# A change to a kernel

A Trainium2 kernel in Tile for eight cores. Each change is traced through the code before it is run; then its result is given, and at the end why.

## The reference

~~~python
import numpy as np
import jax
import jax.numpy as jnp
def _softmax(x, axis=-1):
    return jax.nn.softmax(x, axis=axis)
def _gelu(x):
    return jax.nn.gelu(x, approximate=True)
def _silu(x):
    return jax.nn.silu(x)
def _sigmoid(x):
    return jax.nn.sigmoid(x)
def _layernorm(x, axis=-1, eps=1e-05):
    m = jnp.mean(x, axis=axis, keepdims=True)
    v = jnp.var(x, axis=axis, keepdims=True)
    return (x - m) / jnp.sqrt(v + eps)
def _scatter_add(tgt, idx, src, axis=0):
    return tgt.at[idx].add(src)
def _segment_sum(src, seg, n):
    return jax.ops.segment_sum(src, seg, n)
kernel_name = 'mk_prb_d1_jaxref_r8_0e9f28'
def setup_float32(seed: int=0):
    np.random.seed(seed)
    _w = jnp.asarray
    def _L0_attn_setup():
        import jax, jax.numpy as jnp
        import numpy as np
        N_EMBD = 128
        N_HEAD = 16
        HEAD_DIM = N_EMBD // N_HEAD
        LATENT_DIM = N_EMBD // 2
        B, T = (4, 256)
        key = jax.random.key(0)
        ks = jax.random.split(key, 5)
        def init(k, fan_in, fan_out):
            bound = 1.0 / np.sqrt(fan_in)
            return jax.random.uniform(k, (fan_in, fan_out), jnp.float32, -bound, bound)
        return {'x': jax.random.normal(ks[0], (B, T, N_EMBD), jnp.float32), 'Wc_down': init(ks[1], N_EMBD, LATENT_DIM), 'Wq_up': init(ks[2], LATENT_DIM, N_EMBD), 'Wkv_up': init(ks[3], LATENT_DIM, 2 * HEAD_DIM), 'Wc_proj': init(ks[4], N_EMBD, N_EMBD)}
    _L0_attn_in = _L0_attn_setup()
    def _L0_ffn_setup():
        import jax, jax.numpy as jnp
        import numpy as np
        B, S, D = (2, 256, 128)
        E, K, DFF = (8, 2, 4 * 128)
        EPS_GATE = 1e-08
        EPS_LN = 1e-05
        key = jax.random.key(0)
        ks = jax.random.split(key, 4)
        scaled = lambda k, shape, fan: jax.random.normal(k, shape, jnp.float32) / np.sqrt(fan).astype(np.float32)
        return {'x': jax.random.normal(ks[0], (B, S, D), jnp.float32), 'Wg': scaled(ks[1], (D, E), D), 'bg': jnp.zeros((E,), jnp.float32), 'W1': scaled(ks[2], (E, D, DFF), D), 'b1': jnp.zeros((E, DFF), jnp.float32), 'W2': scaled(ks[3], (E, DFF, D), DFF), 'b2': jnp.zeros((E, D), jnp.float32), 'gamma': jnp.ones((D,), jnp.float32), 'beta': jnp.zeros((D,), jnp.float32)}
    _L0_ffn_in = _L0_ffn_setup()
    _d = {'L0_attn_x': _L0_attn_in['x'], 'L0_attn_Wc_down': _L0_attn_in['Wc_down'], 'L0_attn_Wq_up': _L0_attn_in['Wq_up'], 'L0_attn_Wkv_up': _L0_attn_in['Wkv_up'], 'L0_attn_Wc_proj': _L0_attn_in['Wc_proj'], 'L0_ffn_Wg': _L0_ffn_in['Wg'], 'L0_ffn_bg': _L0_ffn_in['bg'], 'L0_ffn_W1': _L0_ffn_in['W1'], 'L0_ffn_b1': _L0_ffn_in['b1'], 'L0_ffn_W2': _L0_ffn_in['W2'], 'L0_ffn_b2': _L0_ffn_in['b2'], 'L0_ffn_gamma': _L0_ffn_in['gamma'], 'L0_ffn_beta': _L0_ffn_in['beta']}
    _x0 = _d['L0_attn_x']
    _d['L0_attn_x'] = jax.random.normal(jax.random.fold_in(jax.random.key(0), 1), (16, 512, 128), dtype=_x0.dtype)
    del _x0
    return _d
def reference_float32(L0_attn_x, L0_attn_Wc_down, L0_attn_Wq_up, L0_attn_Wkv_up, L0_attn_Wc_proj, L0_ffn_Wg, L0_ffn_bg, L0_ffn_W1, L0_ffn_b1, L0_ffn_W2, L0_ffn_b2, L0_ffn_gamma, L0_ffn_beta):
    def _L0_attn_ref(x, Wc_down, Wq_up, Wkv_up, Wc_proj):
        import jax, jax.numpy as jnp
        import numpy as np
        N_EMBD = 128
        N_HEAD = 16
        HEAD_DIM = N_EMBD // N_HEAD
        LATENT_DIM = N_EMBD // 2
        B, T = (4, 256)
        Bsz, Tlen, C = x.shape
        latent = x @ Wc_down
        q = (latent @ Wq_up).reshape(Bsz, Tlen, N_HEAD, HEAD_DIM)
        kv = latent @ Wkv_up
        k, v = (kv[..., :HEAD_DIM], kv[..., HEAD_DIM:])
        scale = 1.0 / np.sqrt(HEAD_DIM)
        att = jnp.einsum('bthd,bsd->bhts', q, k) * scale
        causal = jnp.tril(jnp.ones((Tlen, Tlen), dtype=bool))
        att = jnp.where(causal[None, None], att, -jnp.inf)
        att = jax.nn.softmax(att, axis=-1)
        y = jnp.einsum('bhts,bsd->bthd', att, v).reshape(Bsz, Tlen, C)
        return y @ Wc_proj
    def _L0_ffn_ref(x, Wg, bg, W1, b1, W2, b2, gamma, beta):
        import jax, jax.numpy as jnp
        import numpy as np
        B, S, D = (2, 256, 128)
        E, K, DFF = (8, 2, 4 * 128)
        EPS_GATE = 1e-08
        EPS_LN = 1e-05
        b, s, d = x.shape
        xf = x.reshape(-1, d)
        T = xf.shape[0]
        num_experts = Wg.shape[1]
        logits = xf @ Wg + bg
        w = jax.nn.softmax(logits, axis=-1)
        top_w, top_idx = jax.lax.top_k(w, K)
        top_w = top_w / (top_w.sum(axis=-1, keepdims=True) + EPS_GATE)
        cw = jnp.zeros((T, num_experts), xf.dtype).at[jnp.arange(T)[:, None], top_idx].add(top_w)
        out = jnp.zeros_like(xf)
        for e in range(num_experts):
            h = jax.nn.gelu(xf @ W1[e] + b1[e], approximate=False)
            y = h @ W2[e] + b2[e]
            out = out + cw[:, e:e + 1] * y
        mu = out.mean(axis=-1, keepdims=True)
        var = out.var(axis=-1, keepdims=True)
        out = (out - mu) / jnp.sqrt(var + EPS_LN) * gamma + beta
        return out.reshape(b, s, d)
    x = L0_attn_x
    xn = _layernorm(x, axis=-1)
    x = x + _L0_attn_ref(xn, L0_attn_Wc_down, L0_attn_Wq_up, L0_attn_Wkv_up, L0_attn_Wc_proj) + _L0_ffn_ref(xn, L0_ffn_Wg, L0_ffn_bg, L0_ffn_W1, L0_ffn_b1, L0_ffn_W2, L0_ffn_b2, L0_ffn_gamma, L0_ffn_beta)
    return x
_drawn_inputs = setup_float32
def setup_float32(seed=0):
    import zlib
    import numpy as np
    out = dict(_drawn_inputs(seed))
    spreads = {'L0_ffn_bg': (0.0, 0.435),
     'L0_ffn_b1': (0.0, 0.8),
     'L0_ffn_b2': (0.0, 0.605),
     'L0_ffn_gamma': (1.0, 0.6),
     'L0_ffn_beta': (0.0, 0.8)}
    factors = {'L0_attn_Wc_down': 3.915,
     'L0_attn_Wq_up': 8.0,
     'L0_attn_Wkv_up': 3.992,
     'L0_attn_Wc_proj': 3.981}
    for name, (base, spread) in spreads.items():
        noise = np.random.default_rng([zlib.crc32(name.encode()), seed]).standard_normal(out[name].shape)
        drawn = base * np.exp(spread * noise) if base else spread * noise
        out[name] = jnp.asarray(drawn.astype(out[name].dtype))
    for name, factor in factors.items():
        out[name] = (out[name] * factor).astype(out[name].dtype)
    return out
def setup_inputs():
    return {k: jnp.asarray(v).astype(jnp.bfloat16) for k, v in setup_float32(0).items()}
def reference(**inputs):
    out = reference_float32(**{k: v.astype(jnp.float32) for k, v in inputs.items()})
    return jax.tree.map(lambda v: v.astype(jnp.bfloat16), out)
~~~

## The kernel

This version passes the check below. Parts that the changes do not touch are left out, as marked.

~~~python
import numpy as np
import ml_dtypes
import concourse.bass as bass
import concourse.tile as tile
from concourse import mybir
F32 = mybir.dt.float32
BF = mybir.dt.bfloat16
F16 = mybir.dt.float16
ACTF = mybir.ActivationFunctionType
ALU = mybir.AluOpType
AX = mybir.AxisListType
NB = 2
# ... lines 13 to 18 stand in the diff
MANUAL = {mybir.EngineType.PE, mybir.EngineType.Activation, mybir.EngineType.DVE}
def _consts(nc):
    ident = np.eye(128, dtype=np.float16)
    p = np.arange(128)
    r = np.arange(32)
    em = np.zeros((128, 4, 128), np.float32)
    for a in range(4):
# ... lines 26 to 36 stand in the diff
    wx = np.zeros((4, 8, 128), np.float32)
    for a in range(4):
        ind[a] = np.tile(t // 32 == a, 8)
        dm[p % 32 == 28 + a, :] = np.where(t // 32 > a, -BIG, 0.0)[None, :]
        wx[a, 0:2, p % 32 == 28 + a] = BIG
        for i in range(3):
            wx[a, 2 + 2 * i:4 + 2 * i, p % 32 == 24 + i] = -1.0
# ... lines 44 to 58 stand in the diff
            tc.psum_pool(name="ps", bufs=1) as ps:
        x_sb = ap.tile([128, NTB, 128], BF, name="x_sb")
        xv = x_d.rearrange("b (i p) c -> p (b i) c", p=128)
        for h in range(4):
            (nc.sync if h % 2 == 0 else nc.scalar).dma_start(out=x_sb[:, 2 * h:2 * h + 2, :], in_=xv[:, 2 * h:2 * h + 2, :])
# ... lines 64 to 70 stand in the diff
        nc.scalar.activation(out=warm[:], in_=warm[:], func=ACTF.Gelu)
        def load(name, shape, dt, src):
            t = wp.tile(shape, dt, name=name)
            nc.sync.dma_start(out=t[:], in_=src)
# ... lines 75 to 83 stand in the diff
        latT = ap.tile([68, NB, 512], F16, name="latT")
        nc.sync.dma_start(out=latT[64:68].rearrange("p b t -> p (b t)"), in_=d_ind[:, :])
        wall = wp.tile([68, 8, 4, 32], BF, name="wall")
        nc.gpsimd.memset(wall[0:64], 0.0)
        nc.sync.dma_start(out=wall[64:68].rearrange("p x j r -> p x (j r)"), in_=d_wx[:, :].rearrange("p (x r) -> p x r", x=8))
        wqv = wq[:].rearrange("p (j i d) -> p j i d", j=4, i=4)
        nc.gpsimd.tensor_copy(out=wall[0:64, 0, :, 0:24].rearrange("p j (i d) -> p j i d", i=3), in_=wqv[:, :, 0:3, :])
        nc.gpsimd.tensor_copy(out=wall[0:64, 1, :, 0:8], in_=wqv[:, :, 3, :])
# ... lines 92 to 108 stand in the diff
        m_all = ap.tile([128, NTB, 160], F16, name="m_all")
        nc.gpsimd.memset(m_all[:], 0.0)
        vaug = ap.tile([128, NTB, 16], F16, name="vaug")
        nc.gpsimd.memset(vaug[:], 1.0)
        with tc.manual_schedule(engines=MANUAL):
            def rstd_of(var_ap, n, tag):
                t = kp.tile([128, n], F32, tag="ve" + tag, name="ve" + tag)
                nc.vector.tensor_scalar(out=t[:], in0=var_ap, scalar1=1e-5, scalar2=None, op0=ALU.add)
                r = kp.tile([128, n], F32, tag="rs" + tag, name="rs" + tag)
                nc.gpsimd.tensor_tensor(out=r[:], in0=t[:], in1=pm[:, 14:15].broadcast_to([128, n]), op=ALU.pow)
                return r
            xn = ap.tile([128, NTB, 128], F16, name="xn")
            xT = ap.tile([128, NTB, 128], F16, name="xT")
            qx = ap.tile([128, 2, NB, 512], F16, name="qx")
            km = ap.tile([128, NB, 3, 512], F16, name="km")
            kd = ap.tile([128, NB, 3, 512], F16, name="kd")
            wav = wall[:].rearrange("p x j r -> p x (j r)")
            stats = []
            def big():
                return ps.tile([128, 2, 512], F32, tag="a", bufs=2, name="big")
            for b in range(NB):
                st = kp.tile([128, 4, 6], F32, tag="st")
                mv = kp.tile([128, 4, 2], F32, tag="mv")
                for i in range(4):
                    nc.vector.bn_stats(out=st[:, i, :], in_=x_sb[:, 4 * b + i, :])
                for i in range(4):
                    nc.vector.bn_aggr(out=mv[:, i, :], in_=st[:, i, :])
# ... lines 136 to 138 left out
                tp = ps.tile([128, 4, 128], F16, tag="sm", bufs=1, name="tp")
# ... lines 140 to 145 left out
                lp = ps.tile([64, 512], F32, tag="sm", bufs=1, name="lp")
# ... lines 147 to 157 left out
                vp = ps.tile([128, 4, 8], F32, tag="sm", bufs=1, name="vp")
# ... lines 159 to 176 left out
            b1h = ap.tile([32, 128], F16, name="b1h")
            b1T = ap.tile([128, 32], F32, name="b1T")
            def b1_job():
                nc.vector.tensor_copy(out=b1h[:], in_=b1r[:])
                b1p = ps.tile([128, 32], F16, tag="sm", bufs=1, name="b1p")
                nc.tensor.transpose(out=b1p[:], in_=b1h[:], identity=ident[0:32, 0:32])
                nc.vector.tensor_copy(out=b1T[:], in_=b1p[:])
# ... lines 184 to 186 left out
            ixf = ap.tile([128, NTB, 2], F32, name="ixf")
            pe8 = ap.tile([128, NTB, 8], F32, name="pe8")
            th = ap.tile([128, NTB, 8], F32, name="th")
            sm = ap.tile([128, NTB], F32, name="sm")
# ... lines 191 to 201 stand in the diff
                for t in range(NTB):
                    nc.tensor.matmul(gp[:, t, :], lhsT=xT[:, t, :], rhs=wg[:], start=(t == 0), stop=(t == NTB - 1),
                                     skip_group_check=True)
                nc.vector.tensor_tensor(out=lg[:], in0=gp[:], in1=bgb[:, None, :].broadcast_to([128, NTB, 8]), op=ALU.add)
            gate_steps.append(gate_0)
# ... lines 207 to 209 left out
            gate_steps.append(gate_1)
            def gate_2():
                nc.vector.tensor_copy(out=ixf[:], in_=ix8[:, :, 0:2])
            gate_steps.append(gate_2)
            def gate_3():
                nc.vector.tensor_tensor(out=pe8[:], in0=mx8[:], in1=mx8[:, :, 0:1].broadcast_to([128, NTB, 8]), op=ALU.subtract)
            gate_steps.append(gate_3)
            def gate_4():
                nc.scalar.activation(out=th[:], in_=pe8[:], func=ACTF.Tanh, scale=0.5)
            gate_steps.append(gate_4)
            def gate_5():
                nc.vector.tensor_scalar(out=pe8[:], in0=th[:], scalar1=-1.0, scalar2=1.0, op0=ALU.mult, op1=ALU.add)
            gate_steps.append(gate_5)
            def gate_6():
                nc.vector.reciprocal(out=pe8[:], in_=pe8[:])
            gate_steps.append(gate_6)
            def gate_7():
                nc.vector.scalar_tensor_tensor(out=pe8[:], in0=th[:], scalar=1.0, in1=pe8[:], op0=ALU.add, op1=ALU.mult)
            gate_steps.append(gate_7)
            def gate_8():
                nc.vector.tensor_reduce(out=sm[:], in_=pe8[:], axis=AX.X, op=ALU.add)
            gate_steps.append(gate_8)
            def gate_9():
                nc.vector.reciprocal(out=rsm[:], in_=sm[:])
            gate_steps.append(gate_9)
            def gate_10():
                nc.vector.tensor_tensor(out=w12[:], in0=pe8[:, :, 0:2], in1=rsm[:, :, None].broadcast_to([128, NTB, 2]), op=ALU.mult)
            gate_steps.append(gate_10)
            def gate_11():
                nc.vector.tensor_reduce(out=den[:], in_=w12[:], axis=AX.X, op=ALU.add)
            gate_steps.append(gate_11)
            def gate_12():
                nc.vector.tensor_scalar(out=den[:], in0=den[:], scalar1=1e-8, scalar2=None, op0=ALU.add)
            gate_steps.append(gate_12)
            def gate_13():
                nc.vector.reciprocal(out=den[:], in_=den[:])
            gate_steps.append(gate_13)
# ... lines 247 to 276 stand in the diff
            tq = proj(0, (0, 1))
            nc.scalar.copy(out=qx[:, :, 0, :], in_=tq[:])
# ... lines 279 to 284 left out
            tk = proj(0, (4, 6))
            nc.scalar.copy(out=km[:, 0, 1:3, :], in_=tk[:])
# ... lines 287 to 327 stand in the diff
                    nc.vector.bn_stats(out=st[:, t, :], in_=acc[:, t, :])
                for t in range(NTB):
                    nc.vector.bn_aggr(out=mv[:, t, :], in_=st[:, t, :])
                rs = rstd_of(mv[:, :, 1], NTB, "f")
                for t in range(NTB):
                    nc.vector.tensor_scalar(out=acc[:, t, :], in0=acc[:, t, :], scalar1=mv[:, t, 0:1],
                                            scalar2=rs[:, t:t + 1], op0=ALU.subtract, op1=ALU.mult)
                nc.gpsimd.tensor_tensor(out=acc[:], in0=acc[:], in1=gam[:, None, :].broadcast_to([128, NTB, 128]), op=ALU.mult)
                nc.gpsimd.tensor_tensor(out=acc[:], in0=acc[:], in1=xb[:], op=ALU.add)
            osb = [ap.tile([128, NB, 128], BF, name=f"osb{n}") for n in range(NT)]
            every = [ap.tile([128, 8, NB, 128], BF, name=f"every{n}") for n in range(NT)]
            out_v = out.rearrange("(r b) (i p) c -> i p r b c", r=8, p=128)
            n_out = [0] * NT
            yT_all = ap.tile([128, NTB, 128], F16, name="yT_all")
# ... lines 342 to 390 left out
                mp = ps.tile([128, 2, 128], F16, tag="sm", bufs=1, name="mp")
# ... lines 392 to 396 left out
            def s2_parts(b, tb, sb, J0, q2, P):
# ... lines 398 to 414 left out
                def fin():
                    nc.scalar.activation(out=P[:, sb, 4 * J0:4 * J0 + 8, :].rearrange("p (j i) t -> p j i t", j=2), in_=ts, func=ACTF.Exp,
                                         scale=float(1.0 / np.sqrt(8.0)))
# ... lines 418 to 422 left out
            def fin_a(b, tb, ya):
                rl = kp.tile([128, 16], F32, tag="rl", name="rl")
                nc.vector.reciprocal(out=rl[:], in_=ya[:, :, 8])
                yn = kp.tile([128, 16, 8], F16, tag="yn", name="yn")
                nc.vector.tensor_tensor(out=yn[:], in0=ya[:, :, 0:8], in1=rl[:, :, None].broadcast_to([128, 16, 8]), op=ALU.mult)
                return yn
            def fin_b(b, tb, yn):
                yt_p = ps.tile([128, 128], F16, tag="sm", bufs=1, name="yt_p")
                nc.tensor.transpose(out=yt_p[:], in_=yn[:].rearrange("p a b -> p (a b)"), identity=ident[:])
                nc.vector.tensor_copy(out=yT_all[:, 4 * b + tb, :], in_=yt_p[:])
            def out_job(g):
                op = ps.tile([128, 128], F32, tag="sm", bufs=1, name="op")
                nc.tensor.matmul(op[:], lhsT=yT_all[:, g, :], rhs=wpj[:], start=True, stop=True)
                b, tb = divmod(g, NT)
                nc.vector.tensor_tensor(out=osb[tb][:, b, :], in0=op[:], in1=acc[:, g, :], op=ALU.add)
                n_out[tb] += 1
                if n_out[tb] == NB:
                    cc.remote_dma_broadcast_einops(every[tb][:].rearrange("p r b c -> p r (b c)"), osb[tb][:].rearrange("p b c -> p (b c)"),
                                                   remote_sem=cc.sems[tb], repeat="R p f -> S p R f")
# ... lines 442 to 456 stand in the diff
                for n, (b, tb) in enumerate(steps):
                    for i0 in {3: (0, 3, 1, 2), 2: (0, 3, 1, 2), 1: (0, 2), 0: (0,)}[tb]:
                        for J0 in (0, 2):
# ... lines 460 to 468 stand in the diff
                pvq = list(range(len(steps)))
                fin_pending, outs_q = [], []
                mq = list(range(len(steps)))
                b1_parts = list(finish_b1_steps)
                sm_free = 0.0
                norm_at = None
                def use(pe, eng, durs, bufs, ready=0.0):
                    idx = sorted(range(len(bufs)), key=lambda i: bufs[i])[:len(durs)]
                    st = max(T["PE"], ready, bufs[idx[-1]])
                    T["PE"] = st + pe
                    for i, d in zip(idx, durs):
                        T[eng] = max(T[eng], T["PE"] + 0.1) + d
                        bufs[i] = T[eng] + 0.1
                    return T[eng]
                while s1q or hq or yq or s2q or pvq or fin_pending or outs_q or norm_at is None:
                    pe = T["PE"]
                    d1, d2 = sorted(D)[:2]
                    a1 = min(A)
                    cand = []
                    s2_ok = bool(s2q) and s2q[0][0] in q2_at and not hq and s2q[0][0] <= pvq[0] + 1
# ... lines 489 to 499 stand in the diff
                        cand.append((max(pe, s1_end[mq[0]], sm_free), -1.0, "m"))
                    if pvq and pvq[0] in ex_end:
                        cand.append((max(pe, ex_end[pvq[0]], sm_free), -2.0, "pv"))
                    if fin_pending:
# ... lines 504 to 511 stand in the diff
                        x1 = x2 = None
                        if s1q and s2_ok and max(d2, s2_at) <= max(pe, st) + 0.35:
                            x1, x2 = s1q[0], s2q[0]
                            if x1[2] == x2[2]:
                                if len(s2q) > 1 and s2q[1][:2] == x2[:2]:
                                    x2 = s2q[1]
                                elif len(s1q) > 1 and s1q[1][:2] == x1[:2]:
                                    x1 = s1q[1]
                        elif name == "s1":
# ... lines 521 to 524 left out
                        if x1:
                            b, tb = steps[x1[0]]
                            while b == 1 and b1_parts:
# ... lines 528 to 539 left out
                        if x1:
                            dd = 0.6 if steps[x1[0]][1] != 2 else 0.47
                            e = use(pt, "DVE", (dd, dd), D)
# ... lines 543 to 546 left out
                            if b1_parts and T["DVE"] > 2.0:
                                b1_parts.pop(0)()
                                T["PE"] += 0.5
                                T["DVE"] = max(T["DVE"], T["PE"]) + 1.0
                        if x2:
                            e = use(pt, "ACT", (0.92,), A, q2_at[x2[0]]) + 0.1
                            s2_left[x2[0]] -= 1
# ... lines 554 to 569 stand in the diff
                        q2s[n] = m_job(*steps[n])
                        T["PE"] = st + 0.2
                        T["DVE"] = max(T["DVE"], T["PE"] + 0.1) + 0.25
                        sm_free = q2_at[n] = T["DVE"] + 0.1
                    elif name == "pv":
                        n = pvq.pop(0)
                        b, tb = steps[n]
                        ya = ps.tile([128, 16, 9], F32, tag="sm", bufs=1, name="ya")
                        for sb in range(tb + 1):
                            pv_job(b, tb, sb, Ps[n], ya)
                        T["PE"] = st + 0.1 + 0.45 * (tb + 1)
                        yn = fin_a(b, tb, ya)
                        T["DVE"] = max(T["DVE"], T["PE"] + 0.1) + 0.45
                        sm_free = T["DVE"] + 0.1
                        fin_pending.append((T["DVE"] + 0.1, b, tb, yn))
                    elif name == "fin":
                        _, b, tb, yn = fin_pending.pop(0)
# ... lines 587 to 591 left out
                    elif name == "out":
                        _, g = outs_q.pop(0)
# ... lines 594 to 597 left out
            with tc.collective(replica_groups=[list(range(8))], shared_outs=[e[:] for e in every], sems=NT) as cc:
                nc.gpsimd.tensor_tensor(out=xb[:], in0=x_sb[:], in1=bet[:, None, :].broadcast_to([128, NTB, 128]), op=ALU.add)
                schedule()
~~~

## The check

Each version is built for the chip and then run in the instruction-level simulator with its race detector on. The run must end, and the outputs must be finite and agree with the reference within bounds. A version can fail by a data race, a semaphore race, a deadlock, NaN or inf, wrong values, a read of memory that it has not written, or a refusal by the build. The simulator fills memory that was never written with NaN and refuses most reads of bytes that still belong to an earlier tile. Tile gives a tile its slot at its first write; tiles of one tag take their slots in the order in which the code first writes them, while other ready work may be reordered; a deadlock over slots is found when the kernel is built.

## Change 1, to the kernel above

~~~diff
--- before.py
+++ after.py
@@ -13,6 +13,7 @@
 NT = 4
 NTB = NB * NT
 NE = 8
+NT256 = 15
 def input_shard_spec():
     return {"L0_attn_x": (("core_a", "core_b", "hbm"), None, None)}
 BIG = 59904.0
@@ -26,11 +27,16 @@
         em[p, a, 32 * a + p % 32] = 1.0
     tri1 = np.where(r[None, :] > (p % 32)[:, None], -1e30, 0.0)
     tri2 = np.where(r[None, :] < (p % 32)[:, None], -1e30, 0.0)
-    big = np.concatenate([em.reshape(128, -1), tri1, tri2], 1)
-    pm = np.zeros((128, 16), np.float32)
-    pm[:, 6:14] = np.arange(8)[None, :]
-    pm[:, 14] = -0.5
-    pm[:, 15] = np.e
+    pm = np.zeros((128, 112), np.float32)
+    pm[:, 0:8] = np.arange(8)
+    pm[:, 8] = -0.5
+    pm[:, 16:24] = 256.0 * np.arange(8)
+    pm[:, 24:88] = 256.0 * np.tril(np.ones((8, 8)), -1).reshape(1, 64)
+    pm[:, 88:112] = 256.0 * np.arange(24)
+    low = np.triu(np.ones((128, 128)), 1)
+    iota = np.tile(np.arange(NT256 * 8, dtype=np.float16), (128, 1))
+    tok = (p[:, None] + 128 * np.arange(8)[None, :]).astype(np.float16)
+    big = np.concatenate([em.reshape(128, -1), tri1, tri2, low], 1)
     t = np.arange(128)
     ind = np.zeros((4, 1024), np.float16)
     dm = np.zeros((128, 128), np.float16)
@@ -44,15 +50,16 @@
             for c in range(4):
                 if a > c:
                     wx[a, 3 + 2 * i, p % 32 == 28 + c] = -BIG
-    return (nc.inline_tensor(np.concatenate([ident, dm], 1), name="c_ih"),
+    return (nc.inline_tensor(np.concatenate([ident, dm, iota, tok], 1), name="c_ih"),
             nc.inline_tensor(big.astype(ml_dtypes.bfloat16), name="c_big"),
             nc.inline_tensor(pm, name="c_pm"),
             nc.inline_tensor(ind, name="c_ind"),
-            nc.inline_tensor(wx.astype(ml_dtypes.bfloat16).reshape(4, 1024), name="c_wx"))
+            nc.inline_tensor(wx.astype(ml_dtypes.bfloat16).reshape(4, 1024), name="c_wx"),
+            nc.inline_tensor(np.ones((1, 1024), np.float16), name="c_one"))
 def kernel(tc, ins, outs):
     nc = tc.nc
     out = outs[0]
-    d_ih, d_big, d_pm, d_ind, d_wx = _consts(nc)
+    d_ih, d_big, d_pm, d_ind, d_wx, d_one = _consts(nc)
     x_d = ins["L0_attn_x"]
     with tc.sbuf_pool(name="w", bufs=1) as wp, tc.sbuf_pool(name="act", bufs=1) as ap, \
             tc.sbuf_pool(name="work", bufs=3) as kp, tc.sbuf_pool(name="pp", bufs=2) as pp, \
@@ -64,7 +71,7 @@
         wz = wp.tile([128, 512], BF, name="wz")
         nc.vector.memset(wz[:], 0.0)
         wps = ps.tile([128, 512], F32, tag="sm", bufs=1, name="wps")
-        for i in range(10):
+        for i in range(12):
             nc.tensor.matmul(wps[:], lhsT=wz[:, 0:128], rhs=wz[:], start=True, stop=True)
         warm = wp.tile([128, 1], F32, name="warm")
         nc.vector.memset(warm[:], 0.0)
@@ -75,9 +82,9 @@
             return t
         def row_bc(name, n):
             return ins[name].rearrange("(o e) -> o e", o=1).broadcast_to([128, n])
-        pm = load("pm", [128, 16], F32, d_pm[:, :])
-        cih = load("cih", [128, 2, 128], F16, d_ih[:, :].rearrange("p (a b) -> p a b", a=2))
-        ident, dm = cih[:, 0], cih[:, 1]
+        pm = load("pm", [128, 112], F32, d_pm[:, :])
+        cih = load("cih", [128, 384], F16, d_ih[:, :])
+        ident, dm, iota, tok = cih[:, 0:128], cih[:, 128:256], cih[:, 256:376], cih[:, 376:384]
         wc = load("wc", [128, 64], BF, ins["L0_attn_Wc_down"][:, :])
         wkv = load("wkv", [64, 16], BF, ins["L0_attn_Wkv_up"][:, :])
         wq = load("wq", [64, 128], BF, ins["L0_attn_Wq_up"][:, :])
@@ -92,17 +99,27 @@
         for i in range(3):
             for v in range(2):
                 nc.gpsimd.tensor_copy(out=wall[0:64, 2 + 2 * i + v, :, 8 * i:8 * i + 8], in_=wkv[:, None, 0:8].broadcast_to([64, 4, 8]))
-        cbig = load("cbig", [128, 576], BF, d_big[:, :])
+        cbig = load("cbig", [128, 704], BF, d_big[:, :])
         em = cbig[:, 0:512].rearrange("p (a t) -> p a t", a=4)
-        tri1, tri2 = cbig[:, 512:544], cbig[:, 544:576]
-        b1r = load("b1r", [32, 128], BF, ins["L0_ffn_b1"].rearrange("e (k p) -> (e k) p", p=128))
+        tri1, tri2, low = cbig[:, 512:544], cbig[:, 544:576], cbig[:, 576:704]
         wg = load("wg", [128, 8], BF, ins["L0_ffn_Wg"][:, :])
         bgb = load("bgb", [128, 8], BF, row_bc("L0_ffn_bg", 8))
-        w1s, w2s = [], []
-        for q in range(4):
-            w1s.append(load(f"w1_{q}", [128, 2, 512], BF, ins["L0_ffn_W1"][2 * q:2 * q + 2].rearrange("e c f -> c e f")))
-            w2s.append(load(f"w2_{q}", [128, 2, 4, 128], BF, ins["L0_ffn_W2"][2 * q:2 * q + 2].rearrange("e (k p) c -> p e k c", p=128)))
+        w1 = wp.tile([128, NE, 512], BF, name="w1")
+        w1b = wp.tile([128, NE, 512], BF, name="w1b")
+        w1h = wp.tile([128, NE, 512], F16, name="w1h")
+        w2 = wp.tile([128, NE, 4, 128], BF, name="w2")
+        nc.gpsimd.memset(w1b[96:128], 0.0)
+        for q in range(2):
+            e4 = slice(4 * q, 4 * q + 4)
+            nc.sync.dma_start(out=w1[0:127, e4], in_=ins["L0_ffn_W1"][e4, 0:127].rearrange("e c f -> c e f"))
+            nc.sync.dma_start(out=w1[127:128, e4], in_=ins["L0_ffn_b1"][e4].rearrange("(o e) f -> o e f", o=1))
+            nc.sync.dma_start(out=w1b[0:127, e4], in_=ins["L0_ffn_W1"][e4, 127:128].rearrange("e o f -> o e f").broadcast_to([127, 4, 512]))
+        for q in range(2):
+            e4 = slice(4 * q, 4 * q + 4)
+            nc.sync.dma_start(out=w2[:, e4], in_=ins["L0_ffn_W2"][e4].rearrange("e (k p) c -> p e k c", p=128))
         b2 = load("b2", [8, 128], BF, ins["L0_ffn_b2"][:, :])
+        ones = wp.tile([128, 128], BF, name="ones")
+        nc.gpsimd.memset(ones[:], 1.0)
         wpj = load("wpj", [128, 128], BF, ins["L0_attn_Wc_proj"][:, :])
         gam = load("gam", [128, 128], BF, row_bc("L0_ffn_gamma", 128))
         bet = load("bet", [128, 128], BF, row_bc("L0_ffn_beta", 128))
@@ -191,11 +208,37 @@
             rsm = ap.tile([128, NTB], F32, name="rsm")
             w12 = ap.tile([128, NTB, 2], F32, name="w12")
             den = ap.tile([128, NTB], F32, name="den")
-            cw = ap.tile([128, NTB, 8], F32, name="cw")
-            oh = ap.tile([128, NTB, 8], F32, name="oh")
-            io8 = pm[:, None, 6:14].broadcast_to([128, NTB, 8])
-            cwh = ap.tile([128, NTB, 8], F16, name="cwh")
-            cwT = ap.tile([8, NTB, 128], F16, name="cwT")
+            U16 = mybir.dt.uint16
+            I32 = mybir.dt.int32
+            o12 = ap.tile([128, 2, NTB, 8], BF, name="o12")
+            mm = ap.tile([128, NTB, 8], BF, name="mm")
+            rks = ap.tile([128, NTB + 1, 8], F32, name="rks")
+            c64 = ap.tile([128, 8, 8], F32, name="c64")
+            tl = ap.tile([128, 8], F32, name="tl")
+            base = ap.tile([128, 8], F32, name="base")
+            cums = ap.tile([128, 8], F32, name="cums")
+            c24 = ap.tile([1, NT256, 8], F32, name="c24")
+            enf = ap.tile([1, NT256], F32, name="enf")
+            eni = ap.tile([1, NT256], I32, name="eni")
+            rb = ap.tile([128, NTB, 8], F32, name="rb")
+            pr = ap.tile([128, 2, NTB, 8], F32, name="pr")
+            pos = ap.tile([128, 16], F32, name="pos")
+            posi = ap.tile([128, 16], I32, name="posi")
+            hli = ap.tile([128, 3, 16], I32, name="hli")
+            hl = ap.tile([128, 3, 16], F16, name="hl")
+            oa = ap.tile([128, 16, 32], F16, name="oa")
+            ob = ap.tile([128, 16, 120], F16, name="ob")
+            tix = ap.tile([128, 240], U16, name="tix")
+            cix = ap.tile([128, 132], U16, name="cix")
+            nc.gpsimd.memset(cix[:], 0)
+            las = ap.tile([32, 120], F16, name="las")
+            selc = ap.tile([128, 8, 8, 16], F16, name="selc")
+            nc.gpsimd.tensor_copy(out=selc[:], in_=ident.rearrange("p (c r) -> p c r", c=8)[:, :, None, :].broadcast_to([128, 8, 8, 16]))
+            xg = ap.tile([128, NT256, 256], F16, name="xg")
+            ysl = ap.tile([128, NT256 + 1, 256], F16, name="ysl")
+            nc.gpsimd.memset(ysl[:, NT256], 0.0)
+            yg = ap.tile([128, 2064], F16, name="yg")
+            held = {}
             gate_steps = []
             def gate_0():
                 gp = ps.tile([128, NTB, 8], F32, tag="sm", bufs=1, name="gp")
@@ -247,30 +290,97 @@
             def gate_14():
                 nc.vector.tensor_tensor(out=w12[:], in0=w12[:], in1=den[:, :, None].broadcast_to([128, NTB, 2]), op=ALU.mult)
             gate_steps.append(gate_14)
-            def gate_15():
-                nc.vector.tensor_tensor(out=cw[:], in0=ixf[:, :, 0:1].broadcast_to([128, NTB, 8]), in1=io8, op=ALU.is_equal)
-            gate_steps.append(gate_15)
-            def gate_16():
-                nc.vector.tensor_tensor(out=cw[:], in0=cw[:], in1=w12[:, :, 0:1].broadcast_to([128, NTB, 8]), op=ALU.mult)
-            gate_steps.append(gate_16)
-            def gate_17():
-                nc.vector.tensor_tensor(out=oh[:], in0=ixf[:, :, 1:2].broadcast_to([128, NTB, 8]), in1=io8, op=ALU.is_equal)
-            gate_steps.append(gate_17)
-            def gate_18():
-                nc.vector.tensor_tensor(out=oh[:], in0=oh[:], in1=w12[:, :, 1:2].broadcast_to([128, NTB, 8]), op=ALU.mult)
-            gate_steps.append(gate_18)
-            def gate_19():
-                nc.vector.tensor_tensor(out=cw[:], in0=cw[:], in1=oh[:], op=ALU.add)
-            gate_steps.append(gate_19)
-            def gate_20():
-                nc.vector.tensor_copy(out=cwh[:], in_=cw[:])
-            gate_steps.append(gate_20)
-            def gate_21():
-                cwt_p = ps.tile([8, NTB, 128], F16, tag="sm", bufs=1, name="cwt_p")
+            def d_onehot():
+                nc.vector.tensor_tensor(out=o12[:], in0=ixf[:].rearrange("p g k -> p k g")[:, :, :, None].broadcast_to([128, 2, NTB, 8]),
+                                        in1=pm[:, None, None, 0:8].broadcast_to([128, 2, NTB, 8]), op=ALU.is_equal)
+            def d_m():
+                nc.vector.tensor_tensor(out=mm[:], in0=o12[:, 0], in1=o12[:, 1], op=ALU.add)
+            def d_rank():
+                rk = ps.tile([128, NTB + 1, 8], F32, tag="sm", bufs=1, name="rk")
+                for g in range(NTB):
+                    nc.tensor.matmul(rk[:, NTB, :], lhsT=ones[:], rhs=mm[:, g, :], start=(g == 0), stop=False, skip_group_check=True)
+                nc.tensor.matmul(rk[:, 0:NTB, :], lhsT=low, rhs=mm[:], start=False, stop=False, skip_group_check=True)
+                for g in range(NTB - 1):
+                    nc.tensor.matmul(rk[:, g + 1:NTB, :], lhsT=ones[:], rhs=mm[:, g:g + 1, :].broadcast_to([128, NTB - 1 - g, 8]),
+                                     start=False, stop=(g == NTB - 2), skip_group_check=True)
+                nc.vector.tensor_copy(out=rks[:], in_=rk[:])
+            def d_cmp():
+                nc.vector.tensor_tensor(out=c64[:], in0=rks[:, NTB, :, None].broadcast_to([128, 8, 8]), in1=pm[:, None, 16:24].broadcast_to([128, 8, 8]), op=ALU.is_gt)
+            def d_tiles():
+                nc.vector.tensor_reduce(out=tl[:], in_=c64[:], axis=AX.X, op=ALU.add)
+            def d_base0():
+                nc.vector.tensor_tensor(out=c64[:], in0=tl[:, None, :].broadcast_to([128, 8, 8]), in1=pm[:, 24:88].rearrange("p (a b) -> p a b", a=8), op=ALU.mult)
+            def d_base():
+                nc.vector.tensor_reduce(out=base[:], in_=c64[:], axis=AX.X, op=ALU.add)
+            def d_cums():
+                nc.vector.scalar_tensor_tensor(out=cums[:], in0=tl[:], scalar=256.0, in1=base[:], op0=ALU.mult, op1=ALU.add)
+            def d_rb():
+                nc.vector.tensor_tensor(out=rb[:], in0=rks[:, 0:NTB, :], in1=base[:, None, :].broadcast_to([128, NTB, 8]), op=ALU.add)
+            def d_pr():
+                nc.vector.tensor_tensor(out=pr[:], in0=o12[:], in1=rb[:, None].broadcast_to([128, 2, NTB, 8]), op=ALU.mult)
+            def d_pos():
+                nc.vector.tensor_reduce(out=pos[:], in_=pr[:].rearrange("p k g e -> p (k g) e"), axis=AX.X, op=ALU.add)
+            def d_posi():
+                nc.vector.tensor_copy(out=posi[:], in_=pos[:])
+            def d_hl():
+                nc.vector.tensor_scalar(out=hli[:, 0], in0=posi[:], scalar1=5, scalar2=None, op0=ALU.logical_shift_right)
+                nc.vector.tensor_scalar(out=hli[:, 1], in0=posi[:], scalar1=31, scalar2=None, op0=ALU.bitwise_and)
+                nc.vector.tensor_scalar(out=hli[:, 2], in0=posi[:], scalar1=4064, scalar2=None, op0=ALU.bitwise_and)
+            def d_hlf():
+                nc.vector.tensor_copy(out=hl[:], in_=hli[:])
+            def d_ob():
+                io = iota[:, None, :].broadcast_to([128, 8, 120])
+                nc.vector.tensor_tensor(out=ob[:, 8:16], in0=hl[:, 0, 8:16, None].broadcast_to([128, 8, 120]), in1=io, op=ALU.is_equal)
+                nc.vector.tensor_tensor(out=ob[:, 0:8], in0=hl[:, 0, 0:8, None].broadcast_to([128, 8, 120]), in1=io, op=ALU.is_equal)
+            def d_oa():
+                nc.vector.tensor_tensor(out=oa[:], in0=hl[:, 1, :, None].broadcast_to([128, 16, 32]), in1=iota[:, None, 0:32].broadcast_to([128, 16, 32]), op=ALU.is_equal)
+            def d_oat():
+                v = oa[:].rearrange("p (k g) r -> p k g r", k=2)
+                nc.vector.tensor_tensor(out=v, in0=v, in1=tok[:, None, :, None].broadcast_to([128, 2, 8, 32]), op=ALU.mult)
+            def d_list():
+                la = ps.tile([32, 120], F32, tag="sm", bufs=1, name="la")
+                for n in range(16):
+                    nc.tensor.matmul(la[:], lhsT=oa[:, n, :], rhs=ob[:, n, :], start=(n == 0), stop=(n == 15))
+                nc.vector.tensor_copy(out=las[:], in_=la[:])
+                lt = ps.tile([128, 2, 120], F32, tag="sm", bufs=1, name="lt")
+                for j in range(2):
+                    nc.tensor.matmul(lt[:, j, :], lhsT=selc[0:32, j].rearrange("p a b -> p (a b)"), rhs=las[:], start=(j == 0), stop=(j == 1), skip_group_check=True)
+                nc.vector.tensor_copy(out=tix[:].rearrange("p (h j) -> p j h", j=2), in_=lt[:])
+                nc.sync.dma_start(out=xT[127:128].rearrange("p a b -> p (a b)"), in_=d_one[:, :])
+                for c in range(4):
+                    nc.gpsimd.indirect_copy(xg[:].rearrange("p a b -> p (a b)")[:, 960 * c:960 * c + 960], xT[:].rearrange("p a b -> p (a b)"),
+                                            tix[:, 60 * c:60 * c + 60], i_know_this_is_slow=True)
+            def d_w1(q):
+                e4 = slice(4 * q, 4 * q + 4)
+                nc.vector.tensor_tensor(out=w1h[:, e4], in0=w1[:, e4], in1=w1b[:, e4], op=ALU.subtract)
+            def d_en():
+                nc.vector.tensor_tensor(out=c24[:], in0=cums[0:1, None, :].broadcast_to([1, NT256, 8]), in1=pm[0:1, 88:88 + NT256, None].broadcast_to([1, NT256, 8]), op=ALU.is_le)
+                nc.vector.tensor_reduce(out=enf[:], in_=c24[:], axis=AX.X, op=ALU.add)
+                nc.vector.tensor_scalar(out=eni[:], in0=enf[:], scalar1=7.0, scalar2=None, op0=ALU.min)
+            def d_cix():
+                ct = ps.tile([128, 8, 16], F32, tag="sm", bufs=1, name="ct")
+                for c in range(8):
+                    for v in (1, 2):
+                        nc.tensor.matmul(ct[:, c, :], lhsT=selc[:, c].rearrange("p a b -> p (a b)"), rhs=hl[:, v, :],
+                                         start=(c == 0 and v == 1), stop=(v == 2), skip_group_check=True)
+                nc.vector.tensor_copy(out=cix[:, 0:128].rearrange("p (n c) -> p c n", c=8), in_=ct[:])
+            cwf = ap.tile([128, 2, NTB, 8], F32, name="cwf")
+            cwh = ap.tile([128, NTB, 8], F16, name="cwh")
+            cwT = ap.tile([8, NTB, 128], F16, name="cwT")
+            def c_cw():
+                nc.vector.tensor_tensor(out=cwf[:], in0=o12[:], in1=w12[:].rearrange("p g k -> p k g")[:, :, :, None].broadcast_to([128, 2, NTB, 8]), op=ALU.mult)
+            def c_sum():
+                nc.vector.tensor_tensor(out=cwh[:], in0=cwf[:, 0], in1=cwf[:, 1], op=ALU.add)
+            def c_t():
+                cp = ps.tile([8, NTB, 128], F16, tag="sm", bufs=1, name="cp")
                 for t in range(NTB):
-                    nc.tensor.transpose(out=cwt_p[:, t, :], in_=cwh[:, t, :], identity=ident[:])
-                nc.vector.tensor_copy(out=cwT[:], in_=cwt_p[:])
-            gate_steps.append(gate_21)
+                    nc.tensor.transpose(out=cp[:, t, :], in_=cwh[:, t, :], identity=ident[:])
+                nc.scalar.copy(out=cwT[:], in_=cp[:])
+            gate_steps = [(gate_2, .1), (d_onehot, .2), (d_m, .15), (d_rank, .4), (d_cmp, .15), (d_tiles, .15), (d_base0, .15), (d_base, .15),
+                          (d_rb, .15), (d_pr, .2), (d_pos, .2), (d_posi, .1), (d_hl, .3), (d_hlf, .15), (d_ob, 2.2), (d_oa, .6), (d_oat, .6),
+                          (d_list, .5), (d_cums, .15), (d_en, .5), (lambda: d_w1(0), 2.2), (lambda: d_w1(1), 2.2)]
+            late_steps = [(d_cix, .3), (gate_3, .15), (gate_4, .1), (gate_5, .15), (gate_6, .5), (gate_7, .15), (gate_8, .15), (gate_9, .15), (gate_10, .15),
+                          (gate_11, .15), (gate_12, .15), (gate_13, .15), (gate_14, .15), (c_cw, .2), (c_sum, .15), (c_t, .1)]
             xn_b(0)
             lat_b(0)
             xn_b(1)
@@ -287,41 +397,52 @@
             for i in (1, 2):
                 kd_of(0, i)
             vproj(0)
-            b1_job()
-            gate_steps = gate_steps[2:]
             acc = ap.tile([128, NTB, 128], F32, name="acc")
-            hTs = {}
             xb = ap.tile([128, NTB, 128], F32, name="xb")
-            def ffn_h(e, k):
-                if k == 0:
-                    hTs[e] = kp.tile([128, 4, NB, 512], BF, tag="hT", bufs=4, name="hT")
-                hp = big()
-                for b in range(NB):
-                    nc.tensor.matmul(hp[:, b, :], lhsT=w1s[e // 2][:, e % 2, 128 * k:128 * k + 128], rhs=xT[:, 4 * b:4 * b + 4, :],
-                                     start=True, stop=True)
-                nc.scalar.activation(out=hTs[e][:, k], in_=hp[:], func=ACTF.Gelu, bias=b1T[:, 4 * e + k:4 * e + k + 1])
-            tms = {}
-            def ffn_y(e, h):
-                hT = hTs[e]
-                yp = ps.tile([128, NT, 128], F32, tag="d", bufs=3, name="yp")
-                for t in range(NT):
-                    for k in range(4):
-                        nc.tensor.matmul(yp[:, t, :], lhsT=hT[:, k, h, 128 * t:128 * t + 128], rhs=w2s[e // 2][:, e % 2, k, :],
-                                         start=(t == 0 and k == 0), stop=(t == NT - 1 and k == 3), skip_group_check=True)
-                g = slice(NT * h, NT * h + NT)
-                cwb = cw[:, g, e:e + 1].broadcast_to([128, NT, 128])
-                if e == 0:
-                    nc.vector.tensor_tensor(out=acc[:, g], in0=yp[:], in1=cwb, op=ALU.mult)
-                else:
-                    tm = kp.tile([128, NT, 128], F32, tag="tm", bufs=3, name="tm")
-                    nc.vector.tensor_tensor(out=tm[:], in0=yp[:], in1=cwb, op=ALU.mult)
-                    nc.gpsimd.tensor_tensor(out=acc[:, g], in0=acc[:, g], in1=tm[:], op=ALU.add)
+            t12 = ap.tile([128, 2, NTB, 128], F32, name="t12")
+            regs = []
+            def ffn_regs():
+                _, v = nc.values_load_multi_w_load_instructions(
+                    eni[0:1, 0:NT256], engines=[mybir.EngineType.PE], min_val=0, max_val=NE - 1,
+                    skip_runtime_bounds_check_because="a count of experts 0..8 clamped to 7 when it is written")
+                regs.extend(v)
+            def ffn_a(n):
+                hp = big().rearrange("p a b -> p (a b)")
+                for k in range(4):
+                    nc.tensor.matmul(hp[:, 256 * k:256 * k + 256], lhsT=w1h[:, bass.ds(regs[n], 1), 128 * k:128 * k + 128].rearrange("p a b -> p (a b)"),
+                                     rhs=xg[:, n, :], start=(k % 2 == 0), stop=(k % 2 == 1), skip_group_check=True)
+                hT = kp.tile([128, 4, 256], BF, tag="hT", bufs=4, name="hT")
+                nc.scalar.activation(out=hT[:].rearrange("p k t -> p (k t)"), in_=hp, func=ACTF.Gelu)
+                held[("h", n)] = hT
+            def ffn_b(n):
+                hT = held.pop(("h", n))
+                if n % 2 == 0:
+                    held["y"] = ps.tile([128, 2, 256], F32, tag="d", bufs=3, name="yp")
+                yp = held["y"]
+                for k in range(4):
+                    nc.tensor.matmul(yp[:, n % 2, :], lhsT=w2[:, bass.ds(regs[n], 1), k, :].rearrange("p a b -> p (a b)"), rhs=hT[:, k, :],
+                                     start=(n % 2 == 0 and k == 0), stop=(k == 3), skip_group_check=True)
+                if n % 2 == 1:
+                    nc.scalar.copy(out=ysl[:, n - 1:n + 1, :], in_=yp[:])
+                elif n == NT256 - 1:
+                    nc.scalar.copy(out=ysl[:, n, :], in_=yp[:, 0])
+            def ffn_gather():
+                for (c0, c1) in ((0, 48), (48, 96), (96, 129)):
+                    nc.gpsimd.indirect_copy(yg[:, 16 * c0:16 * c1], ysl[:, 0:NT256].rearrange("p a b -> p (a b)"), cix[:, c0:c1], i_know_this_is_slow=True)
             def ffn_end():
+                yt = ps.tile([128, 2, NTB, 128], F16, tag="a", bufs=2, name="yt")
+                for k in range(2):
+                    for t in range(NTB):
+                        nc.tensor.transpose(out=yt[:, k, t, :], in_=yg[:, 1024 * k + 128 * t:1024 * k + 128 * t + 128], identity=ident[:])
                 bp = big().rearrange("p a (t c) -> p (a t) c", c=128)
                 for t in range(NTB):
-                    nc.tensor.matmul(bp[:, t, :], lhsT=cwT[:, t, :], rhs=b2[:], start=(t % 4 == 0), stop=(t % 4 == 3),
-                                     skip_group_check=True)
-                nc.vector.tensor_tensor(out=acc[:], in0=acc[:], in1=bp, op=ALU.add)
+                    nc.tensor.matmul(bp[:, t, :], lhsT=cwT[:, t, :], rhs=b2[:], start=(t % 4 == 0), stop=(t % 4 == 3), skip_group_check=True)
+                for t in range(NTB):
+                    nc.scalar.activation(out=t12[:, 0, t, :], in_=yt[:, 0, t, :], func=ACTF.Copy, scale=w12[:, t, 0:1])
+                nc.vector.tensor_tensor(out=t12[:, 1], in0=yt[:, 1], in1=w12[:, :, 1:2].broadcast_to([128, NTB, 128]), op=ALU.mult)
+                nc.vector.tensor_tensor(out=t12[:, 1], in0=t12[:, 1], in1=bp, op=ALU.add)
+                nc.gpsimd.tensor_tensor(out=acc[:], in0=t12[:, 0], in1=t12[:, 1], op=ALU.add)
+            def ffn_norm():
                 st = kp.tile([128, NTB, 6], F32, tag="st8", bufs=1)
                 mv = kp.tile([128, NTB, 2], F32, tag="mv8", bufs=1)
                 for t in range(NTB):
@@ -442,15 +563,24 @@
                     cc.wait_inc(cc.sems[tb], 16, acquire=[every[tb][:]])
                     for b in range(NB):
                         nc.sync.dma_start(out=out_v[tb, :, :, b], in_=every[tb][:, :, b])
-            gs = list(gate_steps)
+            gs, ls = list(gate_steps), list(late_steps)
             T = {"PE": 0.0, "ACT": 0.0, "DVE": 0.0}
             marks = {}
+            def step(q):
+                f, t = q.pop(0)
+                f()
+                T["DVE"] += t + 0.05
+                if f is d_list:
+                    T["PE"] = max(T["PE"], T["DVE"] - 0.8) + 1.2
+                    T["DVE"] = max(T["DVE"], T["PE"] + 0.7)
+                    marks["gather"] = T["DVE"] + 2.0
             def between():
                 if gs:
-                    gs.pop(0)()
-                    T["DVE"] += 0.15
+                    step(gs)
                     if not gs:
-                        marks["gate"] = T["DVE"] + 0.5
+                        ffn_regs()
+                elif ls:
+                    step(ls)
             def schedule():
                 steps = [(b, tb) for tb in (3, 2, 1, 0) for b in range(NB)]
                 s1q = []
@@ -460,9 +590,9 @@
                             s1q.append((n, i0, J0))
                 left = {n: sum(1 for q in s1q if q[0] == n) for n in range(len(steps))}
                 D, A = [0.0] * 3, [0.0] * 2
-                hq = [(e, k) for e in range(NE) for k in range(4)]
-                yq = [(e, h) for e in range(NE) for h in range(NB)]
+                hq, yq = list(range(NT256)), list(range(NT256))
                 h_end, s1_end, q2s, q2_at = {}, {}, {}, {}
+                yg_at = end_at = None
                 s2q = [(n, sb, J0) for n, (b, tb) in enumerate(steps) for sb in range(tb + 1) for J0 in (0, 2)]
                 s2_left = {n: 2 * (tb + 1) for n, (b, tb) in enumerate(steps)}
                 ex_end, Ps = {}, {}
@@ -489,11 +619,14 @@
                     s2_at = max(pe, a1, q2_at[s2q[0][0]]) if s2_ok else 0.0
                     if s1q:
                         cand.append((max(pe, d2), T["DVE"], "s1"))
-                    if hq and hq[0][0] <= yq[0][0] + 3:
-                        cand.append((max(pe, a1), T["ACT"], "h"))
-                    if yq and (yq[0][0], 3) in h_end and "gate" in marks:
-                        pass
-                        cand.append((max(pe, d1, h_end[(yq[0][0], 3)], marks["gate"]), T["DVE"] - 2.0, "y"))
+                    if hq and not gs and hq[0] <= yq[0] + 2:
+                        cand.append((max(pe, a1, marks["gather"] + 1.6 * (256 * hq[0] // 960)), T["ACT"], "h"))
+                    if yq and yq[0] in h_end:
+                        cand.append((max(pe, d1, h_end[yq[0]]), T["ACT"] - 1.0, "y"))
+                    if yg_at is not None and end_at is None:
+                        cand.append((max(pe, sorted(A)[1], yg_at), -1.0, "end"))
+                    if end_at is not None and norm_at is None:
+                        cand.append((max(pe, end_at), -1.0, "norm"))
                     if s2_ok:
                         cand.append((s2_at, T["ACT"], "s2"))
                     if mq and mq[0] in s1_end:
@@ -504,8 +637,6 @@
                         cand.append((max(pe, fin_pending[0][0], sm_free), -3.0, "fin"))
                     if outs_q and norm_at is not None:
                         cand.append((max(pe, outs_q[0][0], norm_at, sm_free), -3.0, "out"))
-                    if not yq and norm_at is None:
-                        cand.append((max(pe, a1), -1.0, "end"))
                     lo = min(c[0] for c in cand)
                     st, _, name = min((c for c in cand if c[0] <= lo + 0.15), key=lambda c: c[1])
                     if name in ("s1", "s2"):
@@ -554,16 +685,30 @@
                             if s2_left[x2[0]] == 0:
                                 ex_end[x2[0]] = e
                     elif name == "h":
-                        e, k = hq.pop(0)
-                        ffn_h(e, k)
-                        h_end[(e, k)] = use(0.65, "ACT", (1.0,), A)
+                        n = hq.pop(0)
+                        ffn_a(n)
+                        h_end[n] = use(0.75, "ACT", (1.0,), A) + 0.1
                     elif name == "y":
-                        e, h = yq.pop(0)
-                        ffn_y(e, h)
-                        use(1.3, "DVE", (0.6,), D, h_end[(e, 3)])
+                        n = yq.pop(0)
+                        ffn_b(n)
+                        T["PE"] = st + 0.75
+                        if n % 2 or not yq:
+                            use(0.0, "ACT", (0.5,), D)
+                        if not yq:
+                            while ls:
+                                between()
+                            ffn_gather()
+                            yg_at = T["ACT"] + 5.5
                     elif name == "end":
                         ffn_end()
-                        use(0.5, "DVE", (5.6,), A)
+                        T["PE"] = st + 2.0
+                        T["ACT"] = max(T["ACT"], T["PE"]) + 1.4
+                        T["DVE"] = max(T["DVE"], T["PE"]) + 2.4
+                        A[0] = A[1] = T["DVE"]
+                        end_at = T["DVE"] + 2.4
+                    elif name == "norm":
+                        ffn_norm()
+                        T["DVE"] = max(T["DVE"], end_at) + 6.0
                         norm_at = T["DVE"] + 4.6
                     elif name == "m":
                         n = mq.pop(0)
~~~

### Trace

1. The hunks, in order.
 - `NT256 = 15` is added.
 - `_consts`: `pm` goes from [128,16] to [128,112] with a new column layout. `low`, `iota`, `tok` and `d_one` are new.
 - Warm-up matmuls go from 10 to 12.
 - Loads: `cih` becomes [128,384] and `cbig` [128,704]. `b1r` is dropped; `w1`, `w1b`, `w1h`, `w2` and `ones` are new.
 - Gate: `cw`, `oh` and `io8` are removed. Dispatch tiles and steps `d_*` and `c_*` are added, with new PSUM tiles `rk`, `la`, `lt`, `ct`, `cp` on tag `sm`.
 - FFN: dense experts become 15 routed slabs of 256 tokens, with `hp` on tag `a`, `yp` on tag `d`, and `yt` on tag `a`. `ffn_norm` is split from `ffn_end`.
 - Scheduler: `step`, `between`, and the candidates h, y, end, norm.

2. Is 15 slabs enough? Each of 1024 tokens picks two experts, so there are 2048 entries. The sum of ceil(c/256) over 8 experts is at most 8+7 = 15. The largest position is 3839, so `posi >> 5` is at most 119, which fits `iota` of 120. `cih` is 128+128+120+8 = 384 columns and `cbig` is 512+32+32+128 = 704. These agree.

3. `d_rank`: does the shared bank accumulate correctly? `rk` is 9*8*4 = 288 bytes, one bank. Only the first matmul has `start=(g == 0)`; it clears the whole bank's bits. As the Trainium skill's PSUM page states, a later matmul without the flag overwrites where the bit is clear and adds where it is set. Thus column 8 gets totals and columns 0..7 get in-block ranks (`low` is strictly upper triangular) plus earlier blocks. For g=0 blocks 1..7 receive block 0's count; for g=6 only block 7 does. The ranks are right.

4. `d_cmp` to `d_pos`: `rks > 256*j` over j=0..7 gives ceil(c/256), using `pm[:, 16:24]`. The strict lower triangle in `pm[:, 24:88]` gives slab starts. `pos` is base plus rank of the chosen expert. The new `pm` reads here land on the columns written for them.

5. `d_list`: `la[r,h]` sums `oa*tok` against `ob`, so it holds the token of slot 32h+r. Values up to 1023 are exact in F16. `selc[p,c,a,r]` is 1 where p = 16c+r, so `lt[q,j,h] = las[16j + q%16, h]`, and `tix` column 2h+j gives slot 32h+16j+r. Unused slots hold 0, which is a legal token. The four gathers cover 4*960 = 3840 = 15*256 columns of `xg`. All are written before `ffn_a` reads them.

6. `ct` for the return path: the two accumulating matmuls per c add `pos & 31` and `pos & 4064`; both are exact in F16. Column 8n+c of `cix` therefore holds the slot of entry 128n+16c+r. Columns 128..131 were zeroed by `memset(cix[:], 0)`, and the gather reads up to 129. That closes the unwritten-index question.

7. Row 127 of `xT` is overwritten with ones. Can this replace the bias add? If the normalized features sum to zero, feature 127 is minus the sum of the others, so `w1 - w1b` for rows 0..126 with `b1` in row 127 gives the same product. `w1b` row 127 is zero by `memset(w1b[96:128], 0.0)`, and the DMA of [0:127] leaves it. Mean subtraction alone makes the sum zero, whatever the scale. Earlier users of `xT`, such as `gate_0`, must precede `d_list` in the code; their call sites and `lat_b(1)` are in left-out lines, so that point stays open.

8. `ffn_a` and `ffn_b` banks. `hp` spans two banks, with start on k=0 and k=2; k=1 and k=3 land on cleared bits and overwrite. `yp` is 2*256*4 = 2048 bytes, one bank. For n=0 k=0 starts; n=1 does not start, overwrites its untouched half, then accumulates. At n=14 only half 0 is written, and only `yp[:, 0]` is copied. `regs` comes from `ffn_regs()`, run once `gs` is empty, and "h" requires `not gs`. Closed.

9. Could the held `yp` starve `s1`? Tag `d` has three slots. `yp` holds one between even and odd n, and a paired `s1` takes two that the DVE frees without waiting for `yp`. With allocation from free slots there is no cycle in the printed code.

10. `ffn_end`: `yt` is 2*8*128*2 = 4096 bytes. ACT reads `yt[:, 0]` in one bank and the DVE reads `yt[:, 1]` in the other, so no bank is shared there. `t12[:, 1] + bp` has one PSUM input. `w12` and `cwT` come from `late_steps`, which `while ls: between()` empties before `ffn_gather`. Closed.

11. Removed names: `b1_job` still mentions `b1r`, but its call is deleted, so the name is never looked up. `cw`, `oh` and `io8` have no surviving printed reader.

12. The re-laid `pm` has an older reader. Before, `pm[:, 14] = -0.5`. Now `pm = np.zeros((128, 112), ...)`, `pm[:, 0:8] = np.arange(8)`, `pm[:, 8] = -0.5`, and the next write starts at column 16. Does any write reach column 14? None does, so it is 0. `rstd_of` is in no hunk and reads `in1=pm[:, 14:15].broadcast_to([128, n]), op=ALU.pow`. It now computes (var+eps)^0 = 1 instead of (var+eps)^-0.5. The bytes are initialized zeros, so neither NaN nor an unwritten read follows.

13. How large is the effect? `rstd_of` is defined ahead of the first normalization; its call for that one is in left-out lines, so only the final one is certain. In `ffn_norm`, `rs = rstd_of(mv[:, :, 1], NTB, "f")` supplies `scalar2=rs[:, t:t + 1]`. With 1, the FFN result is centred but not divided by its deviation. An estimate: pre-activations have deviation about sqrt(1+0.64) = 1.28, GELU and W2 give about 0.9, `b2` brings it near 1.05, and mixing two experts reduces it to around 0.75. The true factor is then about 1.3, varying by token, against 1. The branch, multiplied by `gamma`, is off by tens of percent, far beyond bf16 rounding. If the first normalization uses it as well, tokens are also scaled by a few percent before a sharp softmax and top-2 routing.

14. Ranking: the wrong exponent is met on every schedule, since it is data in a constant, and it yields finite values. The ordering of hidden `xT` readers is only possible trouble, as are builder limits on `indirect_copy`, on which the Trainium skill does not say. The forecast is a run that ends with finite but wrong outputs, because `rstd_of` still takes its exponent from column 14 while the constant moved to column 8.

Verdict before the run: it gives wrong values (chance of passing: 4 in 100).

### Result

The version gave wrong values.

~~~text
AssertionError: relative error 5.575544e-01 > 2e-2
assert 0.5575543500667363 < 0.02
~~~

## Trying a fix

Step 12 found this fault. The relative error 0.5575 against 2e-2 fits `rstd_of` raising to the zero in `pm` column 14. The constant must stand where that reader looks; moving it back there also serves any left-out reader, while columns 8 to 15 have no other printed use.

~~~diff
--- before.py
+++ after.py
@@ -30,5 +30,5 @@
     pm = np.zeros((128, 112), np.float32)
     pm[:, 0:8] = np.arange(8)
-    pm[:, 8] = -0.5
+    pm[:, 14] = -0.5
     pm[:, 16:24] = 256.0 * np.arange(8)
     pm[:, 24:88] = 256.0 * np.tril(np.ones((8, 8)), -1).reshape(1, 64)
~~~

`rstd_of` gets its -0.5 again, so the final normalization divides by the deviation, as does the first one if, as is likely, it uses the same helper. Column 14 lies between the ranges 0:8 and 16:24, so no new table moves. No tile, space or count changes. The remaining risk is a second fault in the routed dispatch, such as a wrong slot or a left-out reader of `xT` after row 127 is replaced, which the wrong exponent could have hidden. Chance of passing: 90 in 100.

The patched version passed the check.

The pass confirms that the misplaced exponent was the fault the check met; the patched version was not run on a chip. The patch cures it and gives up neither the new dispatch nor any overlap. Moving the slice in `rstd_of` to column 8 would have mended that reader as well. That the first normalization uses the helper was a guess at left-out lines, marked as likely, and the run does not settle it.

## Why change 1 failed

The rule comes from the code: a column index and the constant's layout must agree. Before the change, `pm[:, 14] = -0.5` and the slice `pm[:, 14:15]` in `rstd_of` named the same column, and that agreement was all that protected the line. A chip would be harmed too, since the wrong exponent is data, not timing. That follows from the code; not run on a chip.

The trace in hindsight. The forecast was right. Step 12 decided it, and it holds. Step 4's "The new `pm` reads here land on the columns written for them" speaks of the `d_*` steps and holds for them; `rstd_of` is left to step 12. In step 6, 129 is the end of the slice `cix[:, 96:129]`, so the last column read is 128. Recounted: 2048 entries give at most 15 slabs, the largest slot 3839 gives 119, `cih` 384, `cbig` 704, `rk` 288 bytes, `yt` 4096 bytes; all stand. Step 13's sizes are guesses, and the lines of the first normalization that would show a call of `rstd_of` are left out, so its share of the error cannot be read off. Step 7's doubt about `xT` readers and step 14's about `indirect_copy` are settled as far as the check goes, since the patched version keeps both and passed. Step 9 reasons about slots without the left-out `s1` lines.

To carry over. When a change re-lays a packed constant, look up every reader of its columns, including those in functions the diff does not touch, and compare each index with the new layout.
